# A change to a kernel

A Trainium2 kernel in raw Bass. Each change is traced through the code before it is run; then its result is given, and at the end why.

## The inputs

The reference program's inputs, by name, type and shape:

~~~text
x: float32 [6250, 128]
src: int32 [206250]
dst: int32 [206250]
edge_attr_128: float32 [206250, 128]
edge_attr_4: float32 [206250, 4]
edge_attr_8: float32 [206250, 8]
L0_gnn_W_l: float32 [128, 128]
L0_gnn_b_l: float32 [128]
L0_gnn_W_r: float32 [128, 128]
L0_gnn_b_r: float32 [128]
L0_gnn_W_e: float32 [128, 128]
L0_gnn_att: float32 [8, 16]
L0_gnn_b_att: float32 [128]
L0_gnn_W1: float32 [128, 512]
L0_gnn_b1: float32 [512]
L0_gnn_W2: float32 [512, 128]
L0_gnn_b2: float32 [128]
L0_gnn_g1: float32 [128]
L0_gnn_be1: float32 [128]
L0_gnn_g2: float32 [128]
L0_gnn_be2: float32 [128]
L1_gnn_W1_0e: float32 [32, 64]
L1_gnn_W1_1o: float32 [32, 64]
L1_gnn_W_mlp1: float32 [8, 64]
L1_gnn_W_mlp2: float32 [64, 64]
L1_gnn_Wp_00: float32 [64, 32]
L1_gnn_Wp_01: float32 [64, 32]
L1_gnn_Wp_10: float32 [64, 32]
L1_gnn_Wp_11: float32 [64, 32]
L1_gnn_W2_0e: float32 [64, 32]
L1_gnn_W2_1o: float32 [64, 32]
~~~

## The kernel

This version passes the check below. Parts that the changes do not touch are left out, as marked.

~~~python
import numpy as np
from contextlib import ExitStack
import concourse.bass as bass
from concourse import mybir
F32 = mybir.dt.float32
BF16 = mybir.dt.bfloat16
I32 = mybir.dt.int32
ALU = mybir.AluOpType
ACT = mybir.ActivationFunctionType
P = 128
N, E, D, H = 6250, 206250, 128, 8
O = D // H
OX = O + 1
FF = 4 * D
FC = FF // P
MUL, RADIAL, HID = 32, 8, 64
V3 = 3 * MUL
TG = 4
GE = TG * P
G = -(-E // GE)
T = G * TG
E_PAD = G * GE
# ... lines 23 to 27 left out
BLOCKS = BATCHES * NB + 1
PARTS = 3
NARROW = P // PARTS
U = 8
PEEL = G % U + U
# ... lines 33 to 40 left out
class Step:
    def __init__(self, at, i=0, stride=U):
        self.at, self.i, self.stride = at, i, stride
    def back(self, n):
        return Step(self.at - n, self.i, self.stride)
    def index(self, scale=1, plus=0):
        base = self.at * scale + plus
        return base if isinstance(self.i, int) else self.i * (self.stride * scale) + base
    def uses(self, n=1, by=1):
        base = (self.at // n + 1) * by
        return base if isinstance(self.i, int) else self.i * (self.stride // n * by) + base
    def slot(self, n):
        return self.at % n
def at_least(eng, sem, value):
    if not isinstance(value, int) or value > 0:
        eng.wait_ge(sem, value)
def steps(eng, total, peel, unroll, tail, body, last=0):
    for k in range(peel):
        body(Step(k, 0, unroll), lambda lag, k=k: 0 <= k - lag < total)
    with eng.Fori(0, (total - last - peel) // unroll) as i:
        for u in range(unroll):
            body(Step(peel + u, i, unroll), lambda lag: True)
    for k in range(total - last, total + tail):
        body(Step(k, 0, unroll), lambda lag, k=k: 0 <= k - lag < total)
def by_width(eng, narrow, run):
    flag = eng.value_load(narrow[0:1, 0:1], min_val=0, max_val=1)
    with eng.If(flag > 0):
# ... lines 68 to 92 stand in the diff
class Ring:
# ... lines 94 to 109 stand in the diff
        for t in range(TG):
# ... lines 111 to 122 stand in the diff
    return [Step(g, 0, k.stride) for g, at in enumerate(MESSAGE_AT) if at + later == k.at]
def closing(k, lag, live):
    if not live(lag):
        return None
    s, j, n = place(k.back(lag))
    return (s, n, k.back(lag)) if j == n - 1 else None
def bc(ap, axis, n):
    ap = ap.unsqueeze(axis)
    shape = list(ap.shape)
    shape[axis] = n
    return ap.broadcast_to(shape)
def set_up(nc, sb, q, out, acc, ring):
    with ExitStack() as ctx:
        def tile(name, shape, dt=F32):
            return ctx.enter_context(nc.sbuf_tensor("set_" + name, shape, dt))
        used = []
        def sem(name):
            used.append(ctx.enter_context(nc.semaphore("set_" + name)))
            return used[-1]
        BN = NB * P
        CHUNKS = [0, 1, 4, 7, 10, BATCHES]
        SLOTS = 4
        rows = tile("rows", [P, SLOTS, NB, D])
        parts = tile("parts", [P, SLOTS, NB, PARTS, D], BF16)
        proj = ctx.enter_context(nc.psum_tensor("set_proj", [P, 8, BN], F32))
# ... lines 148 to 152 left out
        last_all, same = tile("last_all", [H, T], I32), tile("same", [H, 2, G + 1])
        span, widest = tile("span", [1, G]), tile("widest", [1, 1])
# ... lines 155 to 167 left out
        def in_each(name):
            return q[name].rearrange("(a n) -> a n", a=1).partition_broadcast(P).rearrange("p a n -> p (a n)")
        consts = [(dst_tiles[:, :], q["dst_tiles"]),
                  (base_all[:, :], q["dst_tiles"][0:1, :].partition_broadcast(P).rearrange("p a n -> p (a n)")),
                  (sb["tile_base"][:, :], q["dst_tiles"][0:1, :]),
                  (last_all[:, :], q["dst_tiles"][P - 1:P, :].partition_broadcast(H).rearrange("p a n -> p (a n)")),
# ... lines 174 to 177 left out
                  (sb["W_e"][:, :], q["L0_gnn_W_e"])]
# ... lines 179 to 186 left out
        with nc.Block() as block:
            @block.sync
            def _(sp):
                sp.dma_start(sb["W_l"][:, :], q["L0_gnn_W_l"]).then_inc(weights_loaded, 16)
                for c, loaded in enumerate(x_loaded):
                    cols = slice(CHUNKS[c] * BN, CHUNKS[c + 1] * BN)
                    sp.dma_start(sb["xT"][:, cols], q["xT"][:, cols]).then_inc(loaded, 16)
                    if c == 0:
                        sp.dma_start(sb["b_l"][:, :], in_each("L0_gnn_b_l")).then_inc(weights_loaded, 16)
                for n in range(BATCHES):
                    sp.wait_ge(rows_ready, n + 1)
                    sp.dma_start(nodes("xl", n), rows[:, n % SLOTS, :, :]).then_inc(xl_stored[n % SLOTS], 16)
# ... lines 199 to 201 left out
            def _(pe):
# ... lines 203 to 208 left out
                        last = nc.tensor.matmul(proj[:, n % 8, t * D:(t + 1) * D], sb["xT"][:, (n * NB + t) * P:(n * NB + t + 1) * P], sb["W_l"][:, :], start=True, stop=True)
                    last.then_inc(xl_projected, 1)
            @block.scalar
            def _(act):
# ... lines 213 to 216 left out
                for to, of in consts:
                    act.dma_start(to, of).then_inc(consts_loaded, 16)
            @block.gpsimd
            def _(pool):
                pool.memset(sb["ident"][:, :], 0.0).then_inc(masks, 1)
                pool.memset(sb["att_block"][:, :], 1.0).then_inc(masks, 1)
                pool.iota(p_i[:, :], pattern=[[0, 1]], base=0, channel_multiplier=1).then_inc(masks, 1)
                pool.iota(iota_i[:, :], pattern=[[1, P]], base=0, channel_multiplier=0).then_inc(masks, 1)
                pool.wait_ge(masks, 4)
                pool.affine_select(out=sb["ident"][:, :], in_=sb["ident"][:, :], compare_op=ALU.not_equal, fill=1.0,
                                   base=0, pattern=[[-1, P]], channel_multiplier=1).then_inc(masks, 1)
                pool.affine_select(out=sb["att_block"][:, :], in_=sb["att_block"][:, :], compare_op=ALU.is_ge, fill=0.0,
                                   base=0, pattern=[[-O, H]], channel_multiplier=1).then_inc(masks, 1)
                pool.wait_ge(masks, 6)
                pool.affine_select(out=sb["att_block"][:, :], in_=sb["att_block"][:, :], compare_op=ALU.is_ge, fill=0.0,
                                   base=O - 1, pattern=[[O, H]], channel_multiplier=-1).then_inc(masks, 1)
            @block.vector
            def _(dve):
# ... lines 235 to 242 left out
                dve.tensor_copy(sb["row"][:, :], p_i[:, :])
# ... lines 244 to 246 left out
                for n in range(BATCHES):
                    dve.wait_ge(xl_projected, n + 1)
                    at_least(dve, xl_stored[n % SLOTS], n // SLOTS * 16)
                    nc.vector.tensor_tensor(rows[:, n % SLOTS, :, :], proj[:, n % 8, :].rearrange("p (t f) -> p t f", f=D), bc(sb["b_l"][:, :], 1, NB), ALU.add).then_inc(rows_ready, 1)
                dve.tensor_tensor(limit_sb[:, :], lines[:, 1:], lines[:, 0:TL * P], ALU.is_equal).then_inc(chain, 1)
                dve.wait_ge(chain, 1)
                dve.tensor_scalar(limit_sb[:, :], limit_sb[:, :], 2 * BIG, -BIG, ALU.mult, ALU.add).then_inc(limits_ready, 1)
        with nc.Block() as block:
            @block.sync
            def _(sp):
# ... lines 257 to 260 left out
                sp.dma_start(q["limit"][0:E_PAD].rearrange("(p n) -> p n", p=LINES), limit_sb[:, :]).then_inc(limits_stored, 16)
                sp.dma_start(q["limit"][E_PAD:E_PAD + 1].rearrange("(a n) -> a n", a=1), last_limit[:, :]).then_inc(limits_stored, 16)
                for n in range(BATCHES):
                    sp.wait_ge(parts_ready, n + 1)
                    sp.dma_start(nodes("xr_parts", n), parts[:, n % SLOTS, :, :, :].rearrange("p t c f -> p t (c f)")).then_inc(parts_stored[n % SLOTS], 16)
                for to, of in later:
                    sp.dma_start(to, of).then_inc(ring.later_loaded, 16)
# ... lines 268 to 272 left out
            def _(pool):
# ... lines 274 to 276 left out
            def _(pe):
                pe.wait_ge(consts_loaded, 16 * len(consts))
                for n in range(BATCHES):
                    at_least(pe, parts_ready, n - 7)
                    nc.tensor.matmul(proj[:, n % 8, :], ones_row[:, :], b_r_row[:, :], start=True, stop=False)
                    for t in range(NB):
                        last = nc.tensor.matmul(proj[:, n % 8, t * D:(t + 1) * D], sb["xT"][:, (n * NB + t) * P:(n * NB + t + 1) * P], sb["W_r"][:, :], start=False, stop=t == NB - 1)
                    last.then_inc(xr_projected, 1)
            @block.scalar
            def _(act):
                for n in range(BATCHES + 1):
                    if n < BATCHES:
                        act.wait_ge(xr_projected, n + 1)
                        at_least(act, parts_stored[n % SLOTS], n // SLOTS * 16)
                        nc.scalar.activation(parts[:, n % SLOTS, :, 0, :], proj[:, n % 8, :].rearrange("p (t f) -> p t f", f=D), ACT.Copy).then_inc(high_ready, 1)
                    if n:
                        g = n - 1
                        act.wait_ge(rest_ready, g + 1)
                        nc.scalar.activation(parts[:, g % SLOTS, :, 1, :], proj[:, g % 8, :].rearrange("p (t f) -> p t f", f=D), ACT.Copy).then_inc(mid_ready, 1)
            @block.vector
            def _(dve):
# ... lines 298 to 312 left out
                dve.tensor_tensor(same[:, 0, 0:G], group_first, group_last, ALU.is_equal).then_inc(selects, 1)
                dve.tensor_tensor(same[:, 1, 1:G], group_first[:, 1:G], group_last[:, 0:G - 1], ALU.is_equal).then_inc(selects, 1)
# ... lines 315 to 320 left out
                dve.tensor_scalar(sb["narrow"][:, :], widest[:, :], float(NARROW), None, ALU.is_lt)
                dve.tensor_copy(sb["dst_pos"][:, :], dst_tiles[:, :])
                dve.tensor_copy(sb["first_pos"][:, :], group_first).then_inc(chain, 1)
                dve.tensor_scalar(sb["pass_on"][:, :], base_all[:, :], sb["row"][:, :], None, ALU.is_gt).then_inc(chain, 1)
                dve.tensor_tensor(sb["csel"][:, :], same[:, 0, 0:G], same[:, 1, 0:G], ALU.mult).then_inc(selects, 1)
                short = [(0, FIRST)] + [(sum(SIZES[:n]), sum(SIZES[:n + 1])) for n in range(len(SIZES) - len(LAST), len(SIZES))]
                for lo, hi in short:
                    dve.tensor_tensor(sb["dsel"][:, lo:hi][:, ::-1], same[:, 0, lo:hi], same[:, 1, lo + 1:hi + 1], ALU.mult).then_inc(selects, 1)
                def by_block(ap):
                    return ap.rearrange("p (s j) -> p s j", j=B)
                dve.tensor_tensor(by_block(sb["dsel"][:, FIRST:SHORT])[:, :, ::-1], by_block(same[:, 0, FIRST:SHORT]), by_block(same[:, 1, FIRST + 1:SHORT + 1]), ALU.mult).then_inc(selects, 1)
                dve.wait_ge(chain, 6)
                dve.tensor_scalar(sb["keep"][:, :], base_all[:, :], sb["row"][:, :], None, ALU.is_le)
                dve.tensor_scalar(sb["att_block"][:, :], sb["att_block"][:, :], att_col[:, :], None, ALU.mult)
                dve.wait_ge(selects, 5 + len(short))
                dve.tensor_scalar(sb["csel"][:, :], sb["csel"][:, :], 2 * BIG, -BIG, ALU.mult, ALU.add)
                dve.tensor_scalar(sb["dsel"][:, :], sb["dsel"][:, :], 2 * BIG, -BIG, ALU.mult, ALU.add)
        return used
def attention(nc, sb, q, out, acc, ring):
    with ExitStack() as ctx:
        def tile(name, shape, dt=F32):
            return ctx.enter_context(nc.sbuf_tensor("attn_" + name, shape, dt))
        def bank(name, shape):
            return ctx.enter_context(nc.psum_tensor("attn_" + name, shape, F32))
# ... lines 345 to 364 stand in the diff
        ends = tile("ends", [ROWS, 2, B])
        picked = tile("picked", [ROWS, 2, B])
        carry = tile("carry", [ROWS, 2])
        left = tile("left", [H, 2, B + 1])
# ... lines 369 to 381 stand in the diff
        pre_ready, fifth_ready, leaky_ready, logit_ready = sem("pre_ready"), sem("fifth_ready"), sem("leaky_ready"), sem("logit_ready")
        far_ready, exp_ready, factor_ready, msg_ready = sem("far_ready"), sem("exp_ready"), sem("factor_ready"), sem("msg_ready")
        sums_ready, factored, acc_steps = sem("sums_ready"), sem("factored"), sem("acc_steps")
# ... lines 385 to 393 stand in the diff
        @block.sync
        def _(sp):
            def run(wins):
                rows = NARROW * PARTS if wins == 1 else P
                rel_line = q["rel_group"] if wins == 1 else q["rel_tile"]
                def body(k, live):
# ... lines 400 to 424 stand in the diff
            by_width(sp, sb["narrow"], run)
            sp.wait_ge(ring.later_loaded, 16 * LATER)
        @block.gpsimd
        def _(pool):
            def body(k, live):
                if not live(0) or (isinstance(k.i, int) and k.at < EARLY):
                    return
                if not isinstance(k.i, int) or k.at >= NX:
                    pool.wait_ge(msg_ready, k.back(NX).uses())
                    pool.sem_inc(ring.pool_turn, 1)
                ring.gather(pool, k)
            steps(pool, G, PEEL, U, 0, body, sum(LAST))
        @block.tensor
        def _(pe):
            ident = sb["ident"]
# ... lines 440 to 473 stand in the diff
                                                    is_transpose=True, start=False, stop=t == TG - 1)
                        last.then_inc(pre_ready, 1)
                    for g in messages(k, 1, live):
                        pe.wait_ge(msg_ready, g.uses())
                        pe.wait_ge(onehot_ready, g.uses())
# ... lines 479 to 497 stand in the diff
                steps(pe, G, PEEL, U, TAIL, body, sum(LAST))
            by_width(pe, sb["narrow"], run)
# ... lines 500 to 525 stand in the diff
            ident = sb["ident"]
            dve.memset(att_pad[:, :], 0.0).then_inc(zeroed, 1)
            nc.vector.reduce_sum(head_of[:, :], ident[0:ROWS, 0:ROWS].rearrange("p (j h) -> p h j", h=H), mybir.AxisListType.X).then_inc(zeroed, 1)
            nc.vector.reduce_sum(group_of[:, :], ident[0:ROWS, 0:ROWS].rearrange("p (j h) -> p j h", h=H), mybir.AxisListType.X).then_inc(zeroed, 1)
            dve.tensor_copy(heads_of[:, :].rearrange("p (j h) -> p j h", h=H), bc(ident[0:H, 0:H], 1, B)).then_inc(zeroed, 1)
            dve.memset(right[:, :], -BIG).then_inc(zeroed, 1)
            dve.wait_ge(zeroed, 1)
            dve.tensor_copy(att_pad[:, ROWS - H:ROWS], sb["att_block"][:, :]).then_inc(zeroed, 1)
            dve.memset(left[:, 1, :], -BIG).then_inc(zeroed, 1)
            dve.wait_ge(zeroed, 7)
            def run(wins):
# ... lines 537 to 545 stand in the diff
                        block_of = [dve.value_load(sb["tile_block"][0:1, bass.ds(n.index(TG, w), 1)], min_val=0, max_val=BLOCKS - 2) for w in range(wins)]
                        at_least(dve, acc_steps, first)
                        if j == 0:
                            old = acc[:, bass.ds(block_of[0], 1), :, :].rearrange("p b h o -> p (b h) o")
                            nc.vector.tensor_tensor(old, old, bc(turn_ps[:, s.slot(2), FACTORS:FACTORS + H], 2, OX), ALU.mult).then_inc(factored, 1)
                            dve.wait_ge(factored, s.uses())
                        dve.wait_ge(sums_ready, n.uses())
                        for w in range(wins):
                            if w:
                                dve.wait_ge(acc_steps, first + 2 * w)
                            for part in range(2):
                                to = acc[:, bass.ds(block_of[w] + part, 1), :, :].rearrange("p b h o -> p (b h o)")
# ... lines 558 to 565 stand in the diff
                        dve.wait_ge(max_steps, s.index(MS, M_DROP))
# ... lines 567 to 574 stand in the diff
                        nc.vector.tensor_tensor(picked[0:R, :, 0:n], chain, bc(group_of[0:R, 0:n], 1, 2), ALU.mult).then_inc(max_steps, 1)
                        dve.wait_ge(max_steps, s.index(MS, M_PICKED))
                        nc.vector.reduce_sum(carry[0:R, :], picked[0:R, :, 0:n], mybir.AxisListType.X).then_inc(max_steps, 1)
                        dve.wait_ge(max_steps, s.index(MS, M_CARRY))
                        nc.vector.tensor_tensor_scan(turn_ps[0:R, b, :], limit[0:R, b, 0:GE], logit_ps[0:R, b, :],
                                                     carry[0:R, 0:1], ALU.min, ALU.max).then_inc(max_steps, 1)
# ... lines 581 to 588 stand in the diff
                        at_ends = turn_ps[0:H, b, ENDS:ENDS + 2 * B].rearrange("p (a j) -> p a j", a=2)[:, :, 0:n]
                        nc.vector.tensor_copy(left[:, b, B - n:B - n + 1], before).then_inc(max_steps, 1)
                        nc.vector.tensor_tensor_scan(left[:, b, B - n + 1:B + 1], sb["csel"][:, bass.ds(first.index(), n)], at_ends[:, 1, :],
# ... lines 592 to 601 stand in the diff
                                                     -BIG, ALU.min, ALU.max).then_inc(max_steps, 1)
                        dve.wait_ge(max_steps, s.index(MS, M_PREFIX))
                        at_least(dve, max_turns, s.index(MT))
                        nc.vector.tensor_tensor_scan(top[0:R, ::-1], limit[0:R, b, GE:0:-1], turn_ps[0:R, b, ::-1],
                                                     -BIG, ALU.min, ALU.max).then_inc(max_steps, 1)
                        dve.wait_ge(max_steps, s.index(MS, M_LOCAL))
                        nc.vector.tensor_tensor(ends[0:R, :, 0:n], bc(group_of[0:R, 0:n], 1, 2), bc(top[0:R, 0:GE:GE - 1], 2, n), ALU.mult).then_inc(max_steps, 1)
                    for g in messages(k, 0, live):
# ... lines 610 to 626 stand in the diff
    with ExitStack() as ctx:
        def tile(name, shape, dt=F32):
            return ctx.enter_context(nc.sbuf_tensor("upd_" + name, shape, dt))
        def bank(name, shape):
            return ctx.enter_context(nc.psum_tensor("upd_" + name, shape, F32))
        def sem(name):
            return ctx.enter_context(nc.semaphore("upd_" + name))
        BN = NB * P
        x_rows = tile("x_rows", [P, 4, NB, D])
        x_bias = tile("x_bias", [P, 2, NB, D])
        h_bias = tile("h_bias", [P, 2, NB, D])
        shift = tile("shift", [P, D])
        y = tile("y", [P, NB, D])
# ... lines 640 to 658 left out
        resid = sb["xT"][:, :].rearrange("p (t f) -> p t f", f=D)
# ... lines 660 to 675 left out
        block = ctx.enter_context(nc.Block())
        def nodes(table, k):
            return q[table][bass.ds(k.index(BN), BN), :].rearrange("(t p) f -> p t f", p=P)
        @block.sync
        def _(sp):
# ... lines 681 to 688 left out
            for one in done_with:
                sp.sem_clear(one)
            steps(sp, BATCHES, PN, UN, LAGS, body)
            for b in range(2):
                sp.wait_ge(feat_stored[b], Step(BATCHES - 2 + (BATCHES - b) % 2).uses(2, 16))
        @block.gpsimd
        def _(pool):
# ... lines 696 to 700 left out
            def body(k, live):
# ... lines 702 to 705 left out
                if live(1):
# ... lines 707 to 709 left out
                    to = h_bias[:, g.slot(2), :, :]
                    nc.gpsimd.tensor_tensor(to, h[:, g.slot(2), :, :], bc(node_row("g1"), 1, NB), ALU.mult).then_inc(h_scaled, 1)
                    pool.wait_ge(h_scaled, g.uses())
                    nc.gpsimd.tensor_tensor(to, to, bc(shift[:, :], 1, NB), ALU.add).then_inc(h_bias_ready, 1)
                if live(0):
                    rows = x_rows[:, k.slot(4), :, :]
                    pool.wait_ge(x_loaded[k.slot(4)], k.uses(4, 16))
                    at_least(pool, h_ready, k.back(2).uses())
                    nc.gpsimd.tensor_tensor(x_bias[:, k.slot(2), :, :], rows, bc(node_row("b_att"), 1, NB), ALU.add).then_inc(x_bias_ready, 1)
                    pool.wait_ge(x_bias_ready, k.uses())
                    nc.gpsimd.tensor_tensor(rows, rows, bc(node_row("be2"), 1, NB), ALU.add).then_inc(x_be2_ready, 1)
# ... lines 721 to 724 left out
        def _(pe):
# ... lines 726 to 760 left out
        def _(act):
            def body(k, live):
                if live(1):
                    g = k.back(1)
                    at_least(act, ffn_ready, g.back(1).uses())
                    for c in range(FC):
                        act.wait_ge(hidden_ready, g.index(FC, c + 1))
                        nc.scalar.activation(hidden[:, c, :], hidden_ps[:, c % 2, :], ACT.Gelu, bias=sb["b1"][:, c:c + 1]).then_inc(gelu_ready, 1)
                if live(3):
# ... lines 770 to 772 left out
                    nc.scalar.activation(x2T[:, :], x2T_ps[:, :], ACT.Copy).then_inc(x2T_ready, 1)
                if live(0):
                    act.wait_ge(h_turned, k.uses())
                    at_least(act, hidden_ready, k.index(FC))
                    nc.scalar.activation(hT[:, :], hT_ps[:, :], ACT.Identity, scale=sb["norm_columns"][:, 0:1], bias=sb["norm_columns"][:, 1:2]).then_inc(hT_ready, 1)
                if live(3):
# ... lines 779 to 781 left out
                    nc.scalar.activation(feat[:, g.slot(2), :, :], table_ps[:, :, 0:D], ACT.Copy, scale=FEAT_SCALE).then_inc(feat_ready, 1)
            steps(act, BATCHES, PN, UN, LAGS, body)
        @block.vector
        def _(dve):
# ... lines 786 to 798 left out
            def aggregate(chain, norm):
                chain.wait()
                dve.sem_inc(aggregate_turn, 1)
# ... lines 802 to 879 left out
def convolution(nc, sb, q, out, acc):
    with ExitStack() as ctx:
        def tile(name, shape, dt=F32):
            return ctx.enter_context(nc.sbuf_tensor("conv_" + name, shape, dt))
        def bank(name, shape):
            return ctx.enter_context(nc.psum_tensor("conv_" + name, shape, F32))
        def sem(name):
            return ctx.enter_context(nc.semaphore("conv_" + name))
        NX = 8
        ND = 4
        HE = GE // 2
        DX = 2 * D
        idx = [tile(f"idx{b}", [P, TG], I32) for b in range(ND)]
        rows = tile("rows", [P, NX, TG, D])
        radial = tile("radial", [2 * RADIAL, ND, HE])
        edge4 = tile("edge4", [P, T, 4])
        onehot = tile("onehot", [P, 2, TG, P])
# ... lines 897 to 911 left out
        onehot_ready, hid1_ready, gelu1_ready, hid2_ready, gelu2_ready = sem("onehot_ready"), sem("hid1_ready"), sem("gelu1_ready"), sem("hid2_ready"), sem("gelu2_ready")
        w_ready, scaled_ready, products, vals_ready = sem("w_ready"), sem("scaled_ready"), sem("products"), sem("vals_ready")
        sums_ready, acc_steps = sem("sums_ready"), sem("acc_steps")
# ... lines 915 to 918 left out
        def _(sp):
# ... lines 920 to 932 left out
        def _(pool):
# ... lines 934 to 948 left out
        def _(pe):
            def run(wins):
                def body(k, live):
                    if live(4):
# ... lines 953 to 956 left out
                        for t in range(TG):
                            to = sums_ps[:, g.slot(2), 0:DX] if wins == 1 else sums_ps[:, t // 2, t % 2 * DX:(t % 2 + 1) * DX]
# ... lines 959 to 979 left out
        def _(act):
            act.wait_ge(edge4_loaded, 16)
            def body(k, live):
                if live(2):
# ... lines 984 to 986 left out
                    for t in range(TG):
                        nc.scalar.activation(scaled[:, g.slot(2), t, :], w_ps[:, g.slot(2), t, 0:2 * MUL], ACT.Copy,
                                             scale=edge4[:, bass.ds(g.index(TG, t), 1), 0:1].rearrange("p t c -> p (t c)")).then_inc(scaled_ready, 1)
# ... lines 990 to 1000 left out
        def _(dve):
# ... lines 1002 to 1004 left out
            def run(wins):
                def body(k, live):
# ... lines 1007 to 1012 left out
                    if live(5):
                        g = k.back(5)
                        first = g.index(2 * wins)
                        for w in range(wins):
                            at = dve.value_load(sb["tile_block"][0:1, bass.ds(g.index(TG, w), 1)], min_val=0, max_val=BLOCKS - 2)
# ... lines 1018 to 1027 left out
                    if live(3):
# ... lines 1029 to 1034 left out
                        to, w = vals[:, s, :, :], w_ps[:, s, :, :]
# ... lines 1036 to 1051 left out
def finish_nodes(nc, sb, q, out, acc):
    with ExitStack() as ctx:
        def tile(name, shape, dt=F32):
            return ctx.enter_context(nc.sbuf_tensor("fin_" + name, shape, dt))
        def bank(name, shape):
            return ctx.enter_context(nc.psum_tensor("fin_" + name, shape, F32))
        def sem(name):
            return ctx.enter_context(nc.semaphore("fin_" + name))
        FULL = N // (NB * P)
# ... lines 1061 to 1080 left out
        def _(pe):
# ... lines 1082 to 1098 left out
        def _(act):
# ... lines 1100 to 1107 left out
        def _(pool):
# ... lines 1109 to 1115 left out
        def _(dve):
# ... lines 1117 to 1146 left out
        def _(sp):
# ... lines 1148 to 1155 left out
            for t in range(NB):
                n = min(P, REST - t * P)
                if n > 0:
                    lo = FULL * NB * P + t * P
# ... lines 1160 to 1164 left out
def program(nc, q, out):
    with ExitStack() as ctx:
        def tile(name, shape, dt=F32):
            return ctx.enter_context(nc.sbuf_tensor(name, shape, dt))
        sb = {}
# ... lines 1170 to 1179 left out
        with nc.sbuf_tensor("c_acc_attn", [P, BLOCKS, H, OX], F32) as acc:
# ... lines 1181 to 1185 left out
        with nc.sbuf_tensor("c_acc_conv", [P, BLOCKS, 2 * D], F32) as acc:
            convolution(nc, sb, q, out, acc)
            finish_nodes(nc, sb, q, out, acc)
def conv_weights(w):
# ... lines 1190 to 1201 left out
    for c in range(3):
        lo = MUL * (c + 1)
# ... lines 1204 to 1240 left out
    for name, shape in (("xr_parts", (N_PAD, PARTS * D)), ("rel_group", (E_PAD,)), ("rel_tile", (E_PAD,))):
# ... lines 1242 to 1245 left out
~~~

## The check

Each version is built for the chip and then run in the instruction-level simulator with its race detector on. The run must end, and the outputs must be finite and agree with the reference within bounds. A version can fail by a data race, a semaphore race, a deadlock, NaN or inf, wrong values, a read of memory that it has not written, or a refusal by the build. The simulator fills memory that was never written with NaN and refuses most reads of bytes that still belong to an earlier tile.

## Change 1, to the kernel above

~~~diff
--- before.py
+++ after.py
@@ -68,25 +68,25 @@
         run(1)
     with eng.Else():
         run(TG)
-B = 12
-SPAN = 2 * B
+B = 8
+RING = 3 * B
+SPAN = 2 * RING
 FIRST = G % B if G % B else B
-LAST = [8, 4]
-SIZES = [FIRST] + [B] * ((G - FIRST) // B - 1) + LAST
+LAST = [B, B]
+SIZES = [FIRST] + [B] * ((G - FIRST) // B - len(LAST)) + LAST
 WHERE = [(s, j) for s, n in enumerate(SIZES) for j in range(n)]
-STEADY = B + 7
+STEADY = B + 11
 SHORT = G - sum(LAST)
 def message_steps():
     at = []
     for g, (s, j) in enumerate(WHERE):
-        soonest = g - j + SIZES[s] - 1 + 8
+        soonest = g - j + SIZES[s] - 1 + 12
         if g + STEADY < SHORT:
             at.append(g + STEADY)
         else:
             at.append(max(soonest, SHORT, at[-1] + (at[-2] == at[-1])))
     return at
 MESSAGE_AT = message_steps()
-SAME_SLOT = [sum(SIZES[s % 2:s + 1:2]) for s in range(len(SIZES))]
 ROWS = H * B
 EARLY = 7
 LATER = 11
@@ -94,16 +94,16 @@
     def __init__(self, nc, ctx, q):
         self.q = q
         self.idx = ctx.enter_context(nc.sbuf_tensor("ring_idx", [P, 2, B * TG], I32))
-        self.rows = ctx.enter_context(nc.sbuf_tensor("ring_rows", [P, SPAN, TG, D], F32))
+        self.rows = ctx.enter_context(nc.sbuf_tensor("ring_rows", [P, RING, TG, D], F32))
         self.idx_loaded = [ctx.enter_context(nc.semaphore(f"ring_idx_loaded{b}")) for b in range(2)]
-        self.gathered = [ctx.enter_context(nc.semaphore(f"ring_gathered{b}")) for b in range(SPAN)]
+        self.gathered = [ctx.enter_context(nc.semaphore(f"ring_gathered{b}")) for b in range(RING)]
         self.pool_turn = ctx.enter_context(nc.semaphore("ring_pool_turn"))
         self.later_loaded = ctx.enter_context(nc.semaphore("ring_later_loaded"))
     def load(self, eng, s, first, n):
         eng.dma_start(self.idx[:, s.slot(2), 0:n * TG], self.q["src_tiles"][:, bass.ds(first.index(TG), n * TG)]).then_inc(self.idx_loaded[s.slot(2)], 16)
     def gather(self, pool, k):
         s, j, _ = place(k)
-        b = k.slot(SPAN)
+        b = k.slot(RING)
         if j == 0:
             pool.wait_ge(self.idx_loaded[s.slot(2)], s.uses(2, 16))
             pool.sem_inc(self.pool_turn, 1)
@@ -111,12 +111,11 @@
             pool.indirect_dma_start(self.rows[:, b, t, :], None, self.q["xl"][:, :],
                                     bass.IndirectOffsetOnAxis(ap=self.idx[:, s.slot(2), j * TG + t:j * TG + t + 1], axis=0)
                                     ).then_inc(self.gathered[b], 16)
+def every(k, n):
+    return Step(k.at // n, k.i, k.stride // n)
 def place(g):
     s, j = WHERE[g.at]
     return Step(s, g.i, SPAN // B), j, SIZES[s]
-def lines_in_slot(s):
-    base = 16 * SAME_SLOT[s.at]
-    return base if isinstance(s.i, int) else s.i * (16 * B) + base
 def messages(k, later, live):
     if not isinstance(k.i, int):
         return [k.back(STEADY + later)]
@@ -345,20 +344,23 @@
         def sem(name):
             return ctx.enter_context(nc.semaphore("attn_" + name))
         U = SPAN
-        NX = U
+        NX = RING
         ND = 4
+        NP = 3
+        NM = 3
+        NL = 4
         HX = H * OX
         ENDS, CHAIN, DROPS, FACTORS = TG * ROWS, TG * ROWS + 2 * B, TG * ROWS + 4 * B, TG * ROWS + 4 * B + H
         idx, xl_rows, idx_loaded, rows_gathered = ring.idx, ring.rows, ring.idx_loaded, ring.gathered
-        attrT = sb["xT"][:, 0:ND * GE].rearrange("p (b e) -> p b e", b=ND)
-        xr_win = tile("xr_win", [P, ND, TG, PARTS, D], BF16)
-        rel = tile("rel", [P, ND, GE], BF16)
+        attrT = sb["xT"][:, 0:2 * NP * GE].rearrange("p (b e) -> p b e", b=NP)
+        xr_win = sb["xT"][:, 2 * NP * GE:2 * NP * GE + ND * TG * PARTS * D // 2].bitcast(BF16).rearrange("p (b t c f) -> p b t c f", b=ND, t=TG, c=PARTS)
+        rel = tile("rel", [P, NP, 2 * GE], BF16)
         limit = tile("limit", [ROWS, 2, GE + 1])
-        onehot = tile("onehot", [P, 2, TG, P])
+        onehot = tile("onehot", [P, NM, TG, P])
         far = tile("far", [P, TG, P])
-        onehotT = tile("onehotT", [P, 2, GE], BF16)
+        onehotT = tile("onehotT", [P, NL, GE], BF16)
         fifth = tile("fifth", [P, 2, GE])
-        leaky = tile("leaky", [P, 2, GE])
+        leaky = tile("leaky", [P, NL, GE])
         att_pad = tile("att_pad", [P, 2 * ROWS - H])
         top = tile("top", [ROWS, GE])
         head_of, group_of, heads_of = tile("head_of", [ROWS, H]), tile("group_of", [ROWS, B]), tile("heads_of", [H, ROWS])
@@ -369,13 +371,13 @@
         right = tile("right", [H, B + 1])
         drop = tile("drop", [H, 1])
         drop_row = tile("drop_row", [H, P])
-        msg = tile("msg", [P, 2, TG, H, OX])
+        msg = tile("msg", [P, NM, TG, H, OX])
         pre_ps = bank("pre_ps", [P, 2, GE])
         logit_ps = bank("logit_ps", [P, 2, GE])
         turn_ps = bank("turn_ps", [P, 2, GE])
         sums_ps = bank("sums_ps", [P, 2, GE])
-        attr_xr_loaded = [sem(f"attr_xr_loaded{b}") for b in range(ND)]
-        rel_loaded = [sem(f"rel_loaded{b}") for b in range(ND)]
+        pair_loaded = [sem(f"pair_loaded{b}") for b in range(NP)]
+        xr_loaded = [sem(f"xr_loaded{b}") for b in range(ND)]
         limit_loaded = [sem(f"limit_loaded{b}") for b in range(2)]
         zeroed = sem("zeroed")
         onehot_ready, onehotT_ready = sem("onehot_ready"), sem("onehotT_ready")
@@ -385,9 +387,11 @@
         max_steps = sem("max_steps")
         M_PREFIX, M_LOCAL, M_ENDS, M_LEFT0, M_LEFT, M_RIGHT, M_PICKED, M_CARRY, M_CARRIED, M_TOP, M_DROP, M_SHIFT, M_ROW = range(1, 14)
         MS = 13
+        pe_turn = sem("pe_turn")
         max_turns = sem("max_turns")
         T_ENDS, T_CHAIN, T_EXP = 1, 2, 3
         MT = 3
+        LOGITS, LOCAL, ENDINGS, CHAINED, CHAIN_TURN, CARRIED, SHIFTED, TURNED = 4, 5, 6, 7, 8, 9, 10, 11
         TAIL = MESSAGE_AT[-1] + 2 - (G - 1)
         PEEL = FIRST + U
         block = ctx.enter_context(nc.Block())
@@ -400,25 +404,29 @@
                     if not live(0):
                         return
                     b = k.slot(ND)
-                    at_least(sp, pre_ready, k.back(ND).uses())
-                    sp.dma_start(rel[0:rows, b, :], rel_line[bass.ds(k.index(GE), GE)].rearrange("(a n) -> a n", a=1)
-                                 .partition_broadcast(rows).rearrange("p a n -> p (a n)")).then_inc(rel_loaded[b], 16)
-                    sp.dma_start(attrT[:, b, :], q["attrT"][:, bass.ds(k.index(GE), GE)]).then_inc(attr_xr_loaded[b], 16)
+                    if k.at % 2 == 0:
+                        pair, n = every(k, 2), min(2, G - k.at) if isinstance(k.i, int) else 2
+                        at_least(sp, pre_ready, k.back(2 * NP - 1).uses())
+                        sp.dma_start(rel[0:rows, pair.slot(NP), 0:n * GE], rel_line[bass.ds(k.index(GE), n * GE)].rearrange("(a n) -> a n", a=1)
+                                     .partition_broadcast(rows).rearrange("p a n -> p (a n)")).then_inc(pair_loaded[pair.slot(NP)], 16)
+                        sp.dma_start(attrT[:, pair.slot(NP), 0:n * GE], q["attrT"][:, bass.ds(k.index(GE), n * GE)]).then_inc(pair_loaded[pair.slot(NP)], 16)
                     for w in range(wins):
                         base = sp.value_load(sb["tile_base"][0:1, bass.ds(k.index(TG, w), 1)], min_val=0, max_val=N)
+                        if w == 0:
+                            at_least(sp, pre_ready, k.back(ND).uses())
                         if wins == 1:
-                            sp.dma_start(xr_win[0:rows, b, 0, 0, :], q["xr_parts"][bass.ds(base, NARROW), :].rearrange("n (c f) -> (n c) f", c=PARTS)).then_inc(attr_xr_loaded[b], 16)
+                            sp.dma_start(xr_win[0:rows, b, 0, 0, :], q["xr_parts"][bass.ds(base, NARROW), :].rearrange("n (c f) -> (n c) f", c=PARTS)).then_inc(xr_loaded[b], 16)
                         else:
-                            sp.dma_start(xr_win[:, b, w, :, :], q["xr_parts"][bass.ds(base, rows), :].rearrange("n (c f) -> n c f", c=PARTS)).then_inc(attr_xr_loaded[b], 16)
+                            sp.dma_start(xr_win[:, b, w, :, :], q["xr_parts"][bass.ds(base, rows), :].rearrange("n (c f) -> n c f", c=PARTS)).then_inc(xr_loaded[b], 16)
                     s, j, n = place(k)
-                    if j == 0:
-                        at_least(sp, max_steps, s.back(1).index(MS))
-                    if j == n // 2 and 0 < s.at < len(SIZES) - 1:
+                    if j == 2 and 0 < s.at < len(SIZES) - 1:
                         last = k.back(j + 1)
                         sp.wait_ge(rows_gathered[last.slot(NX)], last.uses(NX, 16 * TG))
                         ring.load(sp, s.back(-1), k.back(j - n), SIZES[s.at + 1])
-                    sp.dma_start(limit[j * H:(j + 1) * H, s.slot(2), :], q["limit"][bass.ds(k.index(GE), GE + 1)].rearrange("(a n) -> a n", a=1)
-                                 .partition_broadcast(H).rearrange("p a n -> p (a n)")).then_inc(limit_loaded[s.slot(2)], 16)
+                    if j == n - 2:
+                        first = q["limit"][bass.ds(k.back(j).index(GE), n * GE)]
+                        at_least(sp, max_steps, s.back(1).index(MS))
+                        sp.dma_start(limit[0:n * H, s.slot(2), :], bass.AP(first.tensor, first.offset, [[GE, n], [0, H], [1, GE + 1]])).then_inc(limit_loaded[s.slot(2)], 16)
                 steps(sp, G, PEEL, U, 0, body, sum(LAST))
                 for b in range(2):
                     sp.wait_ge(idx_loaded[b], 16 * len(range(b, len(SIZES), 2)))
@@ -440,34 +448,37 @@
             pe.wait_ge(zeroed, 6)
             def run(wins):
                 def body(k, live):
-                    if live(3):
-                        g = k.back(3)
+                    if live(LOGITS):
+                        g = k.back(LOGITS)
                         s, j, n = place(g)
                         pe.wait_ge(leaky_ready, g.uses())
                         if j == 0:
                             at_least(pe, max_steps, s.back(1).index(MS))
                         lo = (B - 1 - j) * H
-                        nc.tensor.matmul(logit_ps[0:n * H, s.slot(2), :], att_pad[:, lo:lo + n * H], leaky[:, g.slot(2), :], start=j == 0, stop=j == n - 1).then_inc(logit_ready, 1)
-                    if closing(k, 5, live):
-                        s, n, _ = closing(k, 5, live)
+                        nc.tensor.matmul(logit_ps[0:n * H, s.slot(2), :], att_pad[:, lo:lo + n * H], leaky[:, g.slot(NL), :], start=j == 0, stop=j == n - 1).then_inc(logit_ready, 1)
+                    if closing(k, ENDINGS, live):
+                        s, n, _ = closing(k, ENDINGS, live)
                         pe.wait_ge(max_steps, s.index(MS, M_ENDS))
+                        pe.sem_inc(pe_turn, 1)
                         nc.tensor.matmul(turn_ps[0:H, s.slot(2), ENDS:ENDS + 2 * B].rearrange("p (a j) -> p a j", a=2)[:, :, 0:n],
                                          head_of[0:n * H, :], ends[0:n * H, :, 0:n], start=True, stop=True).then_inc(max_turns, 1)
                     if live(1):
                         g = k.back(1)
                         b = g.slot(ND)
-                        pe.wait_ge(attr_xr_loaded[b], g.uses(ND, 16 * (1 + wins)))
+                        pair, o = every(g, 2), g.at % 2 * GE
+                        pe.wait_ge(pair_loaded[pair.slot(NP)], pair.uses(NP, 32))
                         at_least(pe, leaky_ready, g.back(2).uses())
-                        nc.tensor.matmul(pre_ps[:, g.slot(2), :], sb["W_e"][:, :], attrT[:, b, :], start=True, stop=False)
+                        nc.tensor.matmul(pre_ps[:, g.slot(2), :], sb["W_e"][:, :], attrT[:, pair.slot(NP), o:o + GE], start=True, stop=False)
+                        pe.wait_ge(xr_loaded[b], g.uses(ND, 16 * wins))
                         pe.wait_ge(onehotT_ready, g.uses())
                         if wins == 1:
                             rows = NARROW * PARTS
-                            nc.tensor.matmul(pre_ps[:, g.slot(2), :], xr_win[0:rows, b, 0, 0, :], onehotT[0:rows, g.slot(2), :], start=False, stop=False)
+                            nc.tensor.matmul(pre_ps[:, g.slot(2), :], xr_win[0:rows, b, 0, 0, :], onehotT[0:rows, g.slot(NL), :], start=False, stop=False)
                         else:
                             for t in range(TG):
                                 cols = slice(t * P, (t + 1) * P)
                                 for c in range(PARTS):
-                                    nc.tensor.matmul(pre_ps[:, g.slot(2), cols], xr_win[:, b, t, c, :], onehotT[:, g.slot(2), cols], start=False, stop=False)
+                                    nc.tensor.matmul(pre_ps[:, g.slot(2), cols], xr_win[:, b, t, c, :], onehotT[:, g.slot(NL), cols], start=False, stop=False)
                         pe.wait_ge(rows_gathered[g.slot(NX)], g.uses(NX, 16 * TG))
                         for t in range(TG):
                             last = nc.tensor.matmul(pre_ps[:, g.slot(2), t * P:(t + 1) * P], xl_rows[:, g.slot(NX), t, :], ident[:, :],
@@ -479,19 +490,20 @@
                         at_least(pe, acc_steps, g.back(2 if wins == 1 else 1).uses(1, 2 * wins))
                         for t in range(TG):
                             to = sums_ps[:, g.slot(2), 0:HX] if wins == 1 else sums_ps[:, t // 2, t % 2 * 256:t % 2 * 256 + HX]
-                            last = nc.tensor.matmul(to, onehot[:, g.slot(2), t, :], msg[:, g.slot(2), t, :, :].rearrange("p h o -> p (h o)"),
+                            last = nc.tensor.matmul(to, onehot[:, g.slot(NM), t, :], msg[:, g.slot(NM), t, :, :].rearrange("p h o -> p (h o)"),
                                                     start=wins > 1 or t == 0, stop=wins > 1 or t == TG - 1)
                         last.then_inc(sums_ready, 1)
-                    if closing(k, 5, live):
-                        s, n, _ = closing(k, 5, live)
+                    if closing(k, CHAIN_TURN, live):
+                        s, n, _ = closing(k, CHAIN_TURN, live)
                         pe.wait_ge(max_steps, s.index(MS, M_RIGHT))
                         to = turn_ps[0:n * H, s.slot(2), CHAIN:CHAIN + 2 * B].rearrange("p (a j) -> p a j", a=2)
                         nc.tensor.matmul(to[:, 0, 0:n], heads_of[:, 0:n * H], left[:, s.slot(2), B - n:B], start=True, stop=True)
                         nc.tensor.matmul(to[:, 1, 0:n], heads_of[:, 0:n * H], right[:, B - n + 1:B + 1], start=True, stop=True).then_inc(max_turns, 1)
-                    if closing(k, 7, live):
-                        s, n, _ = closing(k, 7, live)
+                    if closing(k, TURNED, live):
+                        s, n, _ = closing(k, TURNED, live)
                         pe.wait_ge(max_steps, s.index(MS, M_ROW))
                         pe.wait_ge(exp_ready, s.uses())
+                        pe.sem_inc(pe_turn, 1)
                         for t in range(TG):
                             nc.tensor.transpose(turn_ps[:, s.slot(2), t * ROWS:t * ROWS + n * H], top[0:n * H, t * P:(t + 1) * P], ident[0:n * H, 0:n * H])
                         nc.tensor.transpose(turn_ps[:, s.slot(2), DROPS:DROPS + H], drop_row[:, :], ident[0:H, 0:H]).then_inc(max_turns, 1)
@@ -500,26 +512,26 @@
         @block.scalar
         def _(act):
             def body(k, live):
-                if closing(k, 8, live):
-                    s, _, _ = closing(k, 8, live)
+                if closing(k, TURNED + 1, live):
+                    s, _, _ = closing(k, TURNED + 1, live)
                     act.wait_ge(max_turns, s.index(MT, T_EXP))
                     nc.scalar.activation(turn_ps[:, s.slot(2), FACTORS:FACTORS + H], turn_ps[:, s.slot(2), DROPS:DROPS + H], ACT.Exp).then_inc(factor_ready, 1)
-                if closing(k, 7, live):
-                    s, n, _ = closing(k, 7, live)
+                if closing(k, SHIFTED, live):
+                    s, n, _ = closing(k, SHIFTED, live)
                     act.wait_ge(max_steps, s.index(MS, M_SHIFT))
                     nc.scalar.activation(top[0:n * H, :], top[0:n * H, :], ACT.Exp).then_inc(exp_ready, 1)
-                if live(1):
-                    g = k.back(1)
-                    act.wait_ge(pre_ready, g.uses())
-                    at_least(act, leaky_ready, g.back(2).uses())
-                    nc.scalar.activation(fifth[:, g.slot(2), :], pre_ps[:, g.slot(2), :], ACT.Copy, scale=0.2).then_inc(fifth_ready, 1)
+                if live(2):
+                    z = k.back(2)
+                    act.wait_ge(pre_ready, z.uses())
+                    at_least(act, leaky_ready, z.back(2).uses())
+                    nc.scalar.activation(fifth[:, z.slot(2), :], pre_ps[:, z.slot(2), :], ACT.Copy, scale=0.2).then_inc(fifth_ready, 1)
                 for g in messages(k, 0, live):
                     at_least(act, onehot_ready, g.back(1).uses())
                     for t in range(TG):
                         nc.scalar.activation(far[:, t, :], sb["iota"][:, :], ACT.Abs, bias=sb["dst_pos"][:, bass.ds(g.index(TG, t), 1)], scale=-1.0).then_inc(far_ready, 1)
                     act.wait_ge(far_ready, g.uses(1, TG))
-                    at_least(act, sums_ready, g.back(2).uses())
-                    nc.scalar.activation(onehot[:, g.slot(2), :, :], far[:, :, :], ACT.Relu, bias=sb["one"][:, :], scale=-1.0).then_inc(onehot_ready, 1)
+                    at_least(act, sums_ready, g.back(NM).uses())
+                    nc.scalar.activation(onehot[:, g.slot(NM), :, :], far[:, :, :], ACT.Relu, bias=sb["one"][:, :], scale=-1.0).then_inc(onehot_ready, 1)
             steps(act, G, PEEL, U, TAIL, body, sum(LAST))
         @block.vector
         def _(dve):
@@ -537,9 +549,10 @@
                 rows, row = (NARROW * PARTS, sb["window_row"]) if wins == 1 else (P, sb["row"])
                 def body(k, live):
                     if live(0):
-                        dve.wait_ge(rel_loaded[k.slot(ND)], k.uses(ND, 16))
-                        at_least(dve, pre_ready, k.back(2).uses())
-                        nc.vector.tensor_scalar(onehotT[0:rows, k.slot(2), :], rel[0:rows, k.slot(ND), :], row[0:rows, :], None, ALU.is_equal).then_inc(onehotT_ready, 1)
+                        pair, o = every(k, 2), k.at % 2 * GE
+                        dve.wait_ge(pair_loaded[pair.slot(NP)], pair.uses(NP, 32))
+                        at_least(dve, pre_ready, k.back(NL).uses())
+                        nc.vector.tensor_scalar(onehotT[0:rows, k.slot(NL), :], rel[0:rows, pair.slot(NP), o:o + GE], row[0:rows, :], None, ALU.is_equal).then_inc(onehotT_ready, 1)
                     for n in messages(k, 2 if wins == 1 else 1, live):
                         s, j, _ = place(n)
                         first = n.index(2 * wins)
@@ -558,8 +571,13 @@
                                 sums = sums_ps[:, n.slot(2), 0:HX] if wins == 1 else sums_ps[:, w // 2, w % 2 * 256:w % 2 * 256 + HX]
                                 nc.vector.scalar_tensor_tensor(out=to, in0=sums, scalar=sb["pass_on" if part else "keep"][:, bass.ds(n.index(TG, w), 1)], in1=to,
                                                                op0=ALU.mult, op1=ALU.add).then_inc(acc_steps, 1)
-                    if closing(k, 7, live):
-                        s, n, g = closing(k, 7, live)
+                    if live(2):
+                        z = k.back(2)
+                        dve.wait_ge(fifth_ready, z.uses())
+                        at_least(dve, logit_ready, z.back(NL).uses())
+                        nc.vector.tensor_tensor(leaky[:, z.slot(NL), :], pre_ps[:, z.slot(2), :], fifth[:, z.slot(2), :], ALU.max).then_inc(leaky_ready, 1)
+                    if closing(k, SHIFTED, live):
+                        s, n, g = closing(k, SHIFTED, live)
                         R, b = n * H, s.slot(2)
                         dve.wait_ge(max_steps, s.index(MS, M_TOP))
                         nc.vector.tensor_scalar(drop[:, :], left[:, b, B - n:B - n + 1], top[0:H, 0:1], 0.0, ALU.subtract, ALU.min).then_inc(max_steps, 1)
@@ -567,8 +585,8 @@
                         nc.vector.tensor_tensor(top[0:R, :], logit_ps[0:R, b, :], top[0:R, :], ALU.subtract).then_inc(max_steps, 1)
                         nc.vector.tensor_scalar(drop_row[:, :], sb["iota"][0:H, :], sb["first_pos"][:, bass.ds(g.back(n - 1).index(), 1)], drop[:, :],
                                                 ALU.is_equal, ALU.mult).then_inc(max_steps, 1)
-                    if closing(k, 6, live):
-                        s, n, _ = closing(k, 6, live)
+                    if closing(k, CARRIED, live):
+                        s, n, _ = closing(k, CARRIED, live)
                         R, b = n * H, s.slot(2)
                         dve.wait_ge(max_turns, s.index(MT, T_CHAIN))
                         chain = turn_ps[0:R, b, CHAIN:CHAIN + 2 * B].rearrange("p (a j) -> p a j", a=2)[:, :, 0:n]
@@ -581,8 +599,8 @@
                         dve.wait_ge(max_steps, s.index(MS, M_CARRIED))
                         nc.vector.tensor_tensor_scan(top[0:R, ::-1], limit[0:R, b, GE:0:-1], turn_ps[0:R, b, ::-1],
                                                      carry[0:R, 1:2], ALU.min, ALU.max).then_inc(max_steps, 1)
-                    if closing(k, 5, live):
-                        s, n, g = closing(k, 5, live)
+                    if closing(k, CHAINED, live):
+                        s, n, g = closing(k, CHAINED, live)
                         b, first = s.slot(2), g.back(n - 1)
                         before = left[:, 1 - b, B:B + 1]
                         dve.wait_ge(max_turns, s.index(MT, T_ENDS))
@@ -592,10 +610,10 @@
                                                      before, ALU.min, ALU.max).then_inc(max_steps, 1)
                         nc.vector.tensor_tensor_scan(right[:, B - n:B][:, ::-1], sb["dsel"][:, bass.ds(first.index(), n)], at_ends[:, 0, ::-1],
                                                      -BIG, ALU.min, ALU.max).then_inc(max_steps, 1)
-                    if closing(k, 4, live):
-                        s, n, g = closing(k, 4, live)
+                    if closing(k, LOCAL, live):
+                        s, n, g = closing(k, LOCAL, live)
                         R, b = n * H, s.slot(2)
-                        dve.wait_ge(limit_loaded[b], lines_in_slot(s))
+                        dve.wait_ge(limit_loaded[b], s.uses(2, 16))
                         dve.wait_ge(logit_ready, g.uses())
                         at_least(dve, factor_ready, s.back(2).uses())
                         nc.vector.tensor_tensor_scan(turn_ps[0:R, b, :], limit[0:R, b, 0:GE], logit_ps[0:R, b, :],
@@ -610,17 +628,12 @@
                         s, j, _ = place(g)
                         if j == 0:
                             dve.wait_ge(factor_ready, s.uses())
-                        at_least(dve, sums_ready, g.back(2).uses())
-                        to = msg[:, g.slot(2), :, :, :]
+                        at_least(dve, sums_ready, g.back(NM).uses())
+                        to = msg[:, g.slot(NM), :, :, :]
                         weights = turn_ps[:, s.slot(2), 0:TG * ROWS].rearrange("p (t r) -> p t r", t=TG)[:, :, j * H:(j + 1) * H]
                         nc.vector.tensor_copy(to[:, :, :, O], weights)
                         nc.vector.tensor_tensor(to[:, :, :, 0:O], xl_rows[:, g.slot(NX), :, :].rearrange("p t (h o) -> p t h o", o=O),
                                                 bc(weights, 3, O), ALU.mult).then_inc(msg_ready, 1)
-                    if live(1):
-                        z = k.back(1)
-                        dve.wait_ge(fifth_ready, z.uses())
-                        at_least(dve, logit_ready, z.back(2).uses())
-                        nc.vector.tensor_tensor(leaky[:, z.slot(2), :], pre_ps[:, z.slot(2), :], fifth[:, z.slot(2), :], ALU.max).then_inc(leaky_ready, 1)
                 steps(dve, G, PEEL, U, TAIL, body, sum(LAST))
             by_width(dve, sb["narrow"], run)
 def update_nodes(nc, sb, q, out, acc, done_with):
~~~

### Trace

1. The hunks, in order.
   - Constants: `B` 12 to 8, `RING`, `SPAN`, `LAST`, `SIZES`, `STEADY`, the `soonest` offset; `SAME_SLOT` is dropped.
   - Ring: rows and `gathered` sized by `RING`; `every` is added and `lines_in_slot` removed.
   - Attention buffers: `attrT` and `xr_win` both in `sb["xT"]`; `rel`, `onehot`, `onehotT`, `leaky`, `msg` change depth.
   - Semaphores: `pair_loaded`, `xr_loaded`, `pe_turn`; lag names `LOGITS`=4 to `TURNED`=11.
   - Sync: paired loads of rel and attr, index load at `j == 2`, one limit DMA per set.
   - Tensor: new lags and slots, `pe_turn` increments.
   - Scalar: closing lags 12 and 10, fifth at lag 2.
   - Vector: `onehotT` by pair; the leaky block moves from the end of the body to before the closings, at lag 2; closing lags 10, 9, 7, 5; `msg` by `NM`.

2. Constants. G = ceil(206250/512) = 403, `FIRST` = 403 % 8 = 3, and `SIZES` is 3, then 48 eights, then 8, 8, which sums to 403. `PEEL` = 3 + 48 = 51, and the loop has (403 - 16 - 51)/48 = 7 trips exactly. 48 is a multiple of 24, 4, 3 and 2, and `every` gives stride 24, a multiple of `NP` = 3. Slots therefore keep step across trips.

3. Message schedule. Is the set's factor ready when a message starts? For j = 0 of a full set, g + 19 equals g + 7 + 12, the step of the factor at `TURNED + 1`. In the tail, message 368 falls at 387, 371 at 390, 387 at 406, 395 at 414 and 402 at 417. `TAIL` = 417 + 2 - 402 = 17, so the last step is 419, which covers later = 2. This closes.

4. Shared columns of `xT`. attrT takes 2·3·512 = 3072 fp32 columns. xr_win takes 4·4·3·128/2 = 3072 more, ending at 6144. The width of `xT` follows from 13 batches of 512 node columns, 6656. The two views do not overlap each other.

5. SBUF total. Growth per partition: rel 2048, onehot 2048, onehotT 2048, leaky 4096, msg 2176, together 12416 bytes. Freed: xr_win 12288, ring_idx 128, att_pad 256, heads_of 128, and over 100 in the small tiles. The sum does not grow.

6. Paired loads. At k = 6 the pair is 3, slot 0, last used by groups 0 and 1. `at_least(sp, pre_ready, k.back(2 * NP - 1).uses())` waits for 2, so groups 0 and 1 are done. The PE waits `onehotT_ready` before that, so the vector read of `rel` is also done. Two DMAs of 16 give 32 per pair, matching `pair.uses(NP, 32)`. At the boundary, k = 50 loads pair 25, and at = 51 in the loop asks (25//3 + 1)·32 = 288, the same value as the static step. At k = 402 the pair has n = 1. xr_win waits `pre_ready` for k - 4 before the overwrite, and `xr_loaded` counts 16·wins. This part holds.

7. Limit. One DMA at `j == n - 2` raises the slot by 16 per set, matching `s.uses(2, 16)`. Its wait, `s.back(1).index(MS)`, means that sets up to s - 2 finished all 13 steps, so the old reader of the slot is done. Whether the builder takes the three-dimension source against a two-dimension destination is not shown.

8. Deeper slots. `leaky` waits logit of z - 4, `onehotT` waits pre of k - 4, `onehot` and `msg` wait sums of g - 3. Each matches its depth. `fifth` and `pre_ps` keep two slots and wait `leaky_ready` of g - 2.

9. Ring. Gather k waits `msg_ready` for k - 24, with 24 slots. That message falls at step k - 5, before the PE needs row k at step k + 1. Early gathers 0 to 6 now reach into set 1. The set-up lines that load its indices are left out, and `gather` waits on `idx_loaded` anyway.

10. Order of the stages around the moved leaky block. The old vector body ended with leaky, after all closings; the new one has
   `dve.wait_ge(fifth_ready, z.uses())` under `live(2)`, and only then `if closing(k, SHIFTED, live)`.
   The scalar body has first
   `if closing(k, SHIFTED, live)` with `act.wait_ge(max_steps, s.index(MS, M_SHIFT))`,
   and only then `if live(2)` with the activation that raises `fifth_ready`.
   Question: can the two waits of one step face each other?

11. Run it at the first closing. Set 0 has groups 0 to 2, so its SHIFTED step is k = 2 + 10 = 12. On the vector engine, `max_steps` has 3 after LOCAL at k = 7, 6 after CHAINED at k = 9, and 10 after CARRIED at k = 11. DROP and SHIFT, values 11 and 12, are issued at k = 12 inside the SHIFTED block.
   The scalar engine has run fifth for z = 0 to 9 by the end of its step 11, so `fifth_ready` is 10. At its step 12 it waits for `max_steps` ≥ 12, before its fifth for z = 10.
   The vector engine at its step 12 handles `onehotT` of 12, then leaky with z = 10, which waits for `fifth_ready` ≥ 11, before its SHIFTED block.

12. Is there another way out? The only printed increment of `fifth_ready` is the scalar one behind the wait. The increments of `max_steps` to 11 and 12 sit behind the vector wait. The first message is at step 19, so no message block changes the order at k = 12. The Trainium skill's PSUM page states that the ScalarE and VectorE queues are strict FIFO, so neither engine can take its later instruction first. Width does not matter: the scalar body is shared, and the vector order is the same for `run(1)` and `run(TG)`.
   In the earlier version the vector closing at lag 7 stood before leaky, so the scalar wait was met. The move removed exactly that. The two engines wait on each other for ever; the PE then stalls at its logits for group 10 on `leaky_ready`.

13. Other closings, briefly. ENDINGS at 6 needs LOCAL at 5; CHAINED at 7 needs the PE at 6; CHAIN_TURN at 8 needs 7; CARRIED at 9 needs the PE at 8; TURNED at 11 needs SHIFTED at 10. Each takes a result of an earlier step, so none adds a cycle. Only SHIFTED is shared by scalar and vector in the same step, and there the order is crossed.

14. Weighing. Slots, counts, space and schedule hold where printed. A refusal over the limit operand or `bitcast` is only possible. The crossed waits at step 12 are certain on every schedule and arise on the first set, before any message. The forecast is a run that stops with the scalar engine waiting on `max_steps` and the vector engine on `fifth_ready`.

Verdict before the run: it deadlocks (chance of passing: 3 in 100).

### Result

The version deadlocked.

~~~text
DeadlockException: Deadlock detected!
simulate(): machine quiescent with 10 timeline(s) still parked — deadlock:
  Core 0: DVE waits for ACT, ACT waits for DVE.
  The program has branches, so an instruction said to be still to come may never run.
  Core 0: DVE is stuck at I-22798 (EventSemaphore, just before kernel.py:578): attn_fifth_ready (Sem171) is 10 and must be >= 11. ACT I-20079 (Activation, kernel.py:527) would add 1, but comes 2 instructions after I-20076, where ACT is stuck; 104 more instructions would add to it.
  Core 0: ACT is stuck at I-20076 (Activation, kernel.py:522): attn_max_steps (Sem181) is 10 and must be >= 12. DVE I-22801 (TensorScalarPtr, kernel.py:583) would add 1, but comes 2 instructions after I-22798, where DVE is stuck; 379 more instructions would add to it.
  Core 0: SP is stuck at I-53069 (FusedRegOps, just before kernel.py:418): attn_pre_ready (Sem170) is 12 and must be >= 13. PE I-13207 (Matmult, kernel.py:484) would add 1, but comes 6 instructions after I-13199, where PE is stuck; 217 more instructions would add to it.
  Core 0: PE is stuck at I-13199 (Matmult, kernel.py:471): attn_leaky_ready (Sem172) is 10 and must be >= 11. DVE I-22799 (TensorTensor, kernel.py:578) would add 1, but comes 1 instruction after I-22798, where DVE is stuck; 219 more instructions would add to it.
  Core 0: PL is stuck at I-11621 (EventSemaphore, just before kernel.py:111): attn_msg_ready (Sem177) is 0 and must be >= 1. DVE I-22869 (Tensor
~~~

## Trying a fix

Step 11 found it: ACT, holding `attn_max_steps` at 10, needs 12 before group 10's fifth; DVE, holding `attn_fifth_ready` at 10, needs 11 before SHIFTED. One order must be uncrossed; moving the scalar fifth ahead of its exp keeps the change's early leaky block.

~~~diff
--- before.py
+++ after.py
@@ -517,8 +517,4 @@
                     act.wait_ge(max_turns, s.index(MT, T_EXP))
                     nc.scalar.activation(turn_ps[:, s.slot(2), FACTORS:FACTORS + H], turn_ps[:, s.slot(2), DROPS:DROPS + H], ACT.Exp).then_inc(factor_ready, 1)
-                if closing(k, SHIFTED, live):
-                    s, n, _ = closing(k, SHIFTED, live)
-                    act.wait_ge(max_steps, s.index(MS, M_SHIFT))
-                    nc.scalar.activation(top[0:n * H, :], top[0:n * H, :], ACT.Exp).then_inc(exp_ready, 1)
                 if live(2):
                     z = k.back(2)
@@ -526,4 +522,8 @@
                     at_least(act, leaky_ready, z.back(2).uses())
                     nc.scalar.activation(fifth[:, z.slot(2), :], pre_ps[:, z.slot(2), :], ACT.Copy, scale=0.2).then_inc(fifth_ready, 1)
+                if closing(k, SHIFTED, live):
+                    s, n, _ = closing(k, SHIFTED, live)
+                    act.wait_ge(max_steps, s.index(MS, M_SHIFT))
+                    nc.scalar.activation(top[0:n * H, :], top[0:n * H, :], ACT.Exp).then_inc(exp_ready, 1)
                 for g in messages(k, 0, live):
                     at_least(act, onehot_ready, g.back(1).uses())
~~~

At step 12 the fifth of group 10 needs only `pre_ready` from PE step 11 and an older `leaky_ready`, so DVE passes leaky and reaches SHIFTED, which frees the exp; PE needs `exp_ready` one step later. Counts and space are unchanged. The remaining risk is a race hidden behind the deadlock: messages, ring reuse, the tail or the left-out set-up lines have not run. The printed slot waits hold when recounted, which favours a pass. Chance of passing: 85 in 100.

The patched version passed the check.

The run confirms that uncrossing the two scalar blocks ends the deadlock and that no second fault follows; a chip has not run it. The patch cures the fault. All of the change's buffers, lags and its early leaky block stay; only the exp's place ahead of the fifth is given up. One forecast detail is false, that "the left-out set-up lines have not run": `pre_ready` had already reached 12, which needs the gathers issued there.

## Why change 1 failed

ScalarE and VectorE each work off their own queue in order, so a wait also holds back every later increment of that engine. The code gives the two orders, and the Trainium skill's PSUM page gives the rule: the ScalarE and VectorE queues are strict FIFO. Before the change the vector closing stood ahead of leaky, which protected these lines. A chip would hang too (not run); the skill's page on debugging hangs lists unsatisfiable semaphore waits as a cause.

The trace in hindsight. The trace's forecast was right. Steps 10 to 12 decided it.

Step 12 has one false detail: "the PE then stalls at its logits for group 10". `leaky_ready` 10 satisfies the logits of group 9 at k = 13. In that same step the `W_e` matmul of group 12 waits for `g.back(2).uses()` = 11. `pre_ready` at 12 agrees, since groups 0 to 11 are done.

Step 4's width of 6656 rests on left-out values of `NB` and `BATCHES`. The doubts of steps 7 and 14 about the limit operand and `bitcast` are settled as far as the check goes: the build took both, and the patched version passed with them.

To carry over. When a block that waits on another engine, or raises what another waits for, is moved within a step body, list the waits and increments of the engines involved in program order. Then look for a ring of two or more engines in which each wait stands before the increment that another wait of the ring needs, beginning at the first step where the blocks are live together.
